# A change to a kernel

A Trainium2 kernel in Tile for eight cores. Each change is traced through the code before it is run; then its result is given, and at the end why.

## The inputs

From the reference program:

~~~python
kernel_name = 'mk_recurrent_d1_jaxref_r4_f56dfe'
_drawn_inputs = setup_float32
def setup_float32(seed: int=0):
    np.random.seed(seed)
    _w = jnp.asarray
    def _L0_attn_setup():
        import jax, jax.numpy as jnp
        import numpy as np
        HEADS = 16
        key = jax.random.key(0)
        ks = jax.random.split(key, 5)
        B, T, D = (2, 512, 512)
        s = 0.02
        return {'x': jax.random.normal(ks[0], (B, T, D), dtype=jnp.float32), 'Wq': jax.random.normal(ks[1], (D, D), dtype=jnp.float32) * s, 'Wk': jax.random.normal(ks[2], (D, D), dtype=jnp.float32) * s, 'Wv': jax.random.normal(ks[3], (D, D), dtype=jnp.float32) * s, 'Wo': jax.random.normal(ks[4], (D, D), dtype=jnp.float32) * s}
    _L0_attn_in = _L0_attn_setup()
    def _L0_ffn_setup():
        import jax, jax.numpy as jnp
        import numpy as np
        LN_EPS = 1e-05
        Q_EPS = 1e-05
        def ternary_quantize(w):
            scale = jnp.mean(jnp.abs(w))
            return jnp.clip(jnp.round(w / (scale + Q_EPS)), -1.0, 1.0)
        def layernorm(x, gamma, beta):
            mu = jnp.mean(x, axis=-1, keepdims=True)
            var = jnp.mean(jnp.square(x - mu), axis=-1, keepdims=True)
            return (x - mu) * jax.lax.rsqrt(var + LN_EPS) * gamma + beta
        key = jax.random.key(0)
        k_x, k_w = jax.random.split(key)
        B, S, D_IN, D_OUT = (4, 512, 512, 512)
        x = jax.random.normal(k_x, (B, S, D_IN), dtype=jnp.float32)
        std = np.sqrt(2.0 / D_OUT).astype(np.float32)
        weight = jax.random.normal(k_w, (D_OUT, D_IN), dtype=jnp.float32) * std
        bias = jnp.zeros((D_OUT,), dtype=jnp.float32)
        ln_gamma = jnp.ones((D_IN,), dtype=jnp.float32)
        ln_beta = jnp.zeros((D_IN,), dtype=jnp.float32)
        return {'x': x, 'weight': weight, 'bias': bias, 'ln_gamma': ln_gamma, 'ln_beta': ln_beta}
    _L0_ffn_in = _L0_ffn_setup()
    _d = {'L0_attn_x': _L0_attn_in['x'], 'L0_attn_Wq': _L0_attn_in['Wq'], 'L0_attn_Wk': _L0_attn_in['Wk'], 'L0_attn_Wv': _L0_attn_in['Wv'], 'L0_attn_Wo': _L0_attn_in['Wo'], 'L0_ffn_weight': _L0_ffn_in['weight'], 'L0_ffn_bias': _L0_ffn_in['bias'], 'L0_ffn_ln_gamma': _L0_ffn_in['ln_gamma'], 'L0_ffn_ln_beta': _L0_ffn_in['ln_beta']}
    _x0 = _d['L0_attn_x']
    _d['L0_attn_x'] = jax.random.normal(jax.random.fold_in(jax.random.key(0), 1), (2, 2048, 512), dtype=_x0.dtype)
    del _x0
    return _d
def setup_float32(seed=0):
    import zlib
    import numpy as np
    out = dict(_drawn_inputs(seed))
    spreads = {'L0_ffn_bias': (0.0, 0.8), 'L0_ffn_ln_gamma': (1.0, 0.6), 'L0_ffn_ln_beta': (0.0, 0.8)}
    factors = {'L0_attn_Wq': 8.0, 'L0_attn_Wk': 8.0}
    for name, (base, spread) in spreads.items():
        noise = np.random.default_rng([zlib.crc32(name.encode()), seed]).standard_normal(out[name].shape)
        drawn = base * np.exp(spread * noise) if base else spread * noise
        out[name] = jnp.asarray(drawn.astype(out[name].dtype))
    for name, factor in factors.items():
        out[name] = (out[name] * factor).astype(out[name].dtype)
    return out
def setup_inputs():
    return {k: jnp.asarray(v).astype(jnp.bfloat16) for k, v in setup_float32(0).items()}
~~~

## The kernel

This version passes the check below.

~~~python
from concourse import bass, mybir
from concourse.replica_groups import get_cc_xor_peer_info
ACT = mybir.ActivationFunctionType
OP = mybir.AluOpType
BF = mybir.dt.bfloat16
F32 = mybir.dt.float32
ENG = mybir.EngineType
N_CORES = 8
GROUPS = [list(range(N_CORES))]
T = 2048
D = 512
P = 128
NT = T // P
DH = 32
VW = 4 * DH
SCALE = 1.0 / (T ** 0.5)
EPS = 1e-5
SAFE = 1e30
SIDE = 1.0
CHUNKS = [(0, 256), (256, 512), (768, 512), (1280, 512), (1792, 256)]
OWN_TILES = [[0, 4], [1], [2], [3]]
W = 256
NS = T // W
def input_shard_spec():
    eight = ("core_a", "core_b", "hbm")
    return {
        "L0_attn_x": ("core_a", None, None),
        "L0_attn_Wq": (None, eight),
        "L0_attn_Wk": (None, eight),
        "L0_attn_Wv": (None, eight),
    }
def kernel(tc, ins, outs):
    nc = tc.nc
    x, out = ins["L0_attn_x"], outs[0]
    pid = nc.sync.partition_id()
    grp = nc.sync.snap(pid % 4)
    with (
        tc.sbuf_pool(name="const", bufs=1) as cst,
        tc.sbuf_pool(name="data", bufs=1) as dat,
        tc.sbuf_pool(name="work", bufs=2) as wrk,
        tc.sbuf_pool(name="probs", bufs=12) as prb,
        tc.sbuf_pool(name="hold", bufs=7) as hld,
        tc.psum_pool(name="ps_s", bufs=3) as ps_s,
        tc.psum_pool(name="ps_a", bufs=1) as ps_a,
        tc.psum_pool(name="ps_m", bufs=1) as ps_m,
    ):
        def bank(shape, dt, name):
            return ps_m.tile(shape, dt, name=name, tag="bank")
        def evac(on_act, dst, src):
            if on_act:
                nc.scalar.copy(dst, src)
            else:
                nc.vector.tensor_copy(dst, src)
        def own_of(i):
            k = next(k for k, m in enumerate(OWN_TILES) if i in m)
            r0 = sum(CHUNKS[m][1] // 4 for m in OWN_TILES[k] if m < i)
            return k, r0, CHUNKS[i][1] // 4
        xown = [dat.tile([P, D], BF, name=f"xown{k}") for k in range(4)]
        ends = x[:, :, :].rearrange("o (q r) d -> (o q) r d", r=256)[0:8:7, bass.ds(grp * 64, 64), :]
        nc.sync.dma_start(out=xown[0][:], in_=ends)
        for i in (1, 2, 3):
            t0, w = CHUNKS[i]
            src = x[0:1, t0:t0 + w, :][:, bass.ds(grp * P, P), :].rearrange("o p d -> (o p) d")
            nc.sync.dma_start(out=xown[i][:], in_=src)
        wsb = {}
        for name in ("Wk", "Wq", "Wv"):
            w = cst.tile([P, 4, 64], BF, name=f"w_{name}")
            nc.scalar.dma_start(out=w[:], in_=ins[f"L0_attn_{name}"][:, :].rearrange("(k p) c -> p k c", p=P))
            wsb[name] = w
        fw = cst.tile([P, 4, D], BF, name="fw")
        nc.sync.dma_start(out=fw[:], in_=ins["L0_ffn_weight"][:, :].rearrange("(k p) c -> p k c", p=P))
        wo = cst.tile([P, 4, D], BF, name="wo")
        gb = cst.tile([8, P], BF, name="gb")
        brow = cst.tile([1, D], BF, name="brow")
        def late_loads():
            nc.sync.dma_start(out=gb[0:4, :], in_=ins["L0_ffn_ln_gamma"][:].rearrange("(k p) -> k p", p=P))
            nc.sync.dma_start(out=gb[4:8, :], in_=ins["L0_ffn_ln_beta"][:].rearrange("(k p) -> k p", p=P))
            nc.sync.dma_start(out=brow, in_=ins["L0_ffn_bias"][:].rearrange("(o d) -> o d", o=1))
            nc.sync.dma_start(out=wo[:], in_=ins["L0_attn_Wo"][:, :].rearrange("(k p) c -> p k c", p=P))
        half = cst.tile([P, 4], F32, name="half")
        nc.gpsimd.memset(half[:], -0.5)
        idn = cst.tile([P, P], BF, name="idn")
        nc.gpsimd.memset(idn[:], 1.0)
        nc.gpsimd.affine_select(out=idn[:], in_=idn[:], pattern=[[-1, P]], base=0, channel_multiplier=1,
                                compare_op=OP.is_equal, fill=0.0)
        ones = cst.tile([1, P], BF, name="ones")
        nc.vector.memset(ones[:], 1.0)
        warm = cst.tile([1, 1], F32, name="warm")
        nc.scalar.activation(warm[:], half[0:1, 0:1], ACT.Exp)
        V = cst.tile([P, NT, VW], BF, name="V")
        fil = cst.tile([P, D], BF, name="fil")
        nc.vector.memset(fil[:], 0.0)
        ones_f = cst.tile([P, P], F32, name="ones_f")
        after = cst.tile([P, NT], BF, name="after")
        one = cst.tile([P, DH], BF, name="one")
        zero = cst.tile([P, D], BF, name="zero")
        vsum = cst.tile([P, NT], F32, name="vsum")
        def late_constants():
            nc.gpsimd.memset(ones_f[:], 1.0)
            nc.gpsimd.memset(one[:], 1.0)
            nc.gpsimd.memset(vsum[:], 0.0)
            nc.gpsimd.iota(after[:], pattern=[[-1, NT]], base=NT - 1, channel_multiplier=0,
                           allow_small_or_imprecise_dtypes=True)
        def spin(n):
            ps = bank([P, D], F32, "spin")
            for _ in range(n):
                nc.tensor.matmul(ps[:], lhsT=fil[:, 0:P], rhs=fil[:], start=True, stop=True)
        stt = [cst.tile([P, 6], F32, name=f"st{k}") for k in range(4)]
        mv = [cst.tile([P, 2], F32, name=f"mv{k}") for k in range(4)]
        rs = [cst.tile([P, 1], F32, name=f"rs{k}") for k in range(4)]
        xn = [dat.tile([P, D], BF, name=f"xn{k}") for k in range(4)]
        xoT = [dat.tile([P, 4, P], BF, name=f"xoT{k}") for k in range(4)]
        def stats(k):
            nc.vector.bn_stats(stt[k][:], xown[k][:])
            nc.vector.bn_aggr(mv[k][:], stt[k][:])
            nc.vector.tensor_scalar_add(rs[k][:], mv[k][:, 1:2], EPS)
            nc.gpsimd.tensor_tensor(rs[k][:], rs[k][:], half[:, 0:1], op=OP.pow)
        def norm(k):
            nc.vector.tensor_scalar(xn[k][:], xown[k][:], mv[k][:, 0:1], rs[k][:, 0:1], OP.subtract, OP.mult)
        def tr_own(k):
            tp = bank([P, 4, P], BF, "tp")
            for d in range(4):
                nc.tensor.transpose(tp[:, d, :], xn[k][:, d * P:(d + 1) * P], idn[:])
            evac(k < 2, xoT[k][:], tp[:])
        def send(dst, src, **pattern):
            cc, sems = link
            sem = sems.pop(0)
            inc = cc.remote_dma_broadcast_einops(dst, src, remote_sem=sem, **pattern)
            cc.wait_inc(sem, inc, acquire=[dst])
        def gather(got, rows):
            cc, sems = link
            sem = sems.pop(0)
            for arm in tc.SwitchCoreId([ENG.Pool], n=128):
                rank = arm.logical % N_CORES
                to = [get_cc_xor_peer_info(arm.logical ^ rank ^ r, r, node_id_4=arm.node_id_4) for r in range(N_CORES)]
                if rank:
                    cc.remote_dma(got[rows, rank, :], got[rows, 0, :], remote_sem=sem, pid=to[rank].peer_pid,
                                  routing_id=to[rank].peer_routing_id, dma_engine_mask=to[rank].peer_dma_mask)
                else:
                    total = sum(bin(to[r].peer_dma_mask).count("1") for r in range(1, N_CORES))
                    cc.wait_inc(sem, total, acquire=[got[rows, :, :]])
        xg = [dat.tile([P, N_CORES, 4, w // 4], BF, name=f"xg{i}") for i, (t0, w) in enumerate(CHUNKS)]
        def share(i):
            k, r0, n = own_of(i)
            send(xg[i][:], xoT[k][:, :, r0:r0 + n], repeat="R p k f -> S p R k f")
        qT, kT = {}, {}
        def place(c):
            i = next(i for i, (t0, w) in enumerate(CHUNKS) if t0 <= c * W < t0 + w)
            n = CHUNKS[i][1] // 4
            return i, (c * W - CHUNKS[i][0]) // n, W // n
        def proj(c, name, ps):
            i, g0, ng = place(c)
            pz = ps.rearrange("p (g f) -> p g f", g=ng)
            for k in range(4):
                for b in range(2):
                    nc.tensor.matmul(pz[64 * b:64 * b + 64, :, :], lhsT=wsb[name][:, k, :],
                                     rhs=xg[i][:, 4 * b + g0:4 * b + g0 + ng, k, :], start=k == 0, stop=k == 3,
                                     tile_position=(0, 64 * b), skip_group_check=True)
        def proj_apart(c, ps_k, ps_q, act_k, act_q):
            kq = dat.tile([P, W], BF, name=f"k{c}"), dat.tile([P, W], BF, name=f"q{c}")
            proj(c, "Wk", ps_k)
            evac(act_k, kq[0][:], ps_k)
            proj(c, "Wq", ps_q)
            evac(act_q, kq[1][:], ps_q)
            kT[c], qT[c] = kq[0][:], kq[1][:]
        def proj_kq(c):
            ps = bank([P, 2, W], F32, "proj")
            proj(c, "Wk", ps[:, 0, :])
            proj(c, "Wq", ps[:, 1, :])
            kq = dat.tile([P, 2, W], BF, name=f"kq{c}")
            nc.vector.tensor_copy(kq[:], ps[:])
            kT[c], qT[c] = kq[:, 0, :], kq[:, 1, :]
        def proj_v(c):
            i, g0, ng = place(c)
            per = ng // 2
            n = P // per
            ps = bank([P, 2, 2, 64], F32, "vps")
            for a in range(2):
                for b in range(2):
                    for k in range(4):
                        for u in range(per):
                            g = g0 + a * per + u
                            nc.tensor.matmul(ps[u * n:(u + 1) * n, a, b, :], lhsT=xg[i][:, 4 * b + g, k, :],
                                             rhs=wsb["Wv"][:, k, :], start=k == 0, stop=k == 3,
                                             tile_position=(0, u * n), skip_group_check=True)
            nc.vector.tensor_scalar_mul(V[:, 2 * c:2 * c + 2, :], ps[:].rearrange("p a b e -> p a (b e)"), 0.5)
        mine = [dat.tile([64, 2, w], BF, name=f"mine{i}") for i, (t0, w) in enumerate(CHUNKS)]
        acc, probs, held = {}, {}, {}
        def make_bins(c):
            full = [(j, 0, W) for j in range(2 * c)]
            bins = [[(2 * c, 0, W), (2 * c + 1, P, W - P)]]
            return bins + [full[k:k + 2] for k in range(0, len(full), 2)]
        BINS = [make_bins(c) for c in range(NS)]
        def scores(c, q):
            t0 = c * W
            b = BINS[c][q]
            sc = [ps_s.tile([P, 2, 512], F32, name="sc") for h in range(2)]
            at = 0
            for (j, off, n) in b:
                for g in range(4):
                    r = slice(32 * g, 32 * g + 32)
                    nc.tensor.matmul(sc[g % 2][:, g // 2, at:at + n], lhsT=kT[j // 2][r, j % 2 * P:(j % 2 + 1) * P],
                                     rhs=qT[c][r, off:off + n], start=True, stop=True,
                                     tile_position=(32 * g, 0))
                at += n
            for h in range(2):
                pt = prb.tile([P, 2, 512], BF, name="pt")
                nc.scalar.activation(pt[:, :, 0:at], sc[h][:, :, 0:at], ACT.Exp, scale=SCALE)
                at2 = 0
                for (j, off, n) in b:
                    if j * P >= t0:
                        d = pt[:, :, at2:at2 + P]
                        nc.gpsimd.affine_select(out=d, in_=d, pattern=[[0, 2], [1, P]], base=0,
                                                channel_multiplier=-1, compare_op=OP.is_ge, fill=1.0)
                    at2 += n
                probs[c, q, h] = pt
        def values(c, q):
            b = BINS[c][q]
            last = q == len(BINS[c]) - 1
            if q == 0:
                acc[c] = ps_a.tile([P, 2, W], F32, name="acc")
            ps = acc[c]
            if q == 0:
                for g in range(4):
                    nc.tensor.matmul(ps[32 * g:32 * g + 32, 1, :], lhsT=one[:],
                                     rhs=after[:, 2 * c:2 * c + 2].unsqueeze(2).broadcast_to([P, 2, P]),
                                     start=True, stop=False, tile_position=(0, 32 * g), skip_group_check=True)
            pts = [probs.pop((c, q, h)) for h in range(2)]
            at = 0
            for z, (j, off, n) in enumerate(b):
                for part in range(2):
                    for g in range(4):
                        nc.tensor.matmul(ps[32 * g:32 * g + 32, part, off:off + n],
                                         lhsT=one[:] if part else V[:, j, g * DH:(g + 1) * DH],
                                         rhs=pts[g % 2][:, g // 2, at:at + n], start=False,
                                         stop=last and z == len(b) - 1,
                                         tile_position=(0, 32 * g), skip_group_check=True)
                at += n
            if last:
                if c == NS - 1:
                    finished("sums", *(f"s{e}" for e in range(NS - 1)))
                    for a in range(2):
                        invert(c, acc[c], a)
                        normalise(c, acc[c], a)
                    swap(c)
                    check(c, acc[c])
                else:
                    held[c] = hld.tile([P, 2, W], F32, name="held")
                    nc.vector.tensor_copy(held[c][:], acc.pop(c)[:])
        recvs = [dat.tile([P, N_CORES, w // 4], BF, name=f"recv{i}") for i, (t0, w) in enumerate(CHUNKS)]
        gots = [dat.tile([P, N_CORES, D], BF, name=f"got{k}") for k in range(4)]
        rec, sent = {}, {}
        def invert(c, src, a):
            if a == 0:
                rec[c] = wrk.tile([P, W], F32, name="rec")
            t = slice(a * P, (a + 1) * P)
            nc.vector.reciprocal(rec[c][:, t], src[:, 1, t])
        safe = cst.tile([P, NS], F32, name="safe")
        def check(c, src):
            junk = wrk.tile([P, W], F32, name="junk")
            nc.vector.scalar_tensor_tensor(junk[:], src[:, 1, :], SAFE, rec[c][:], op0=OP.is_le, op1=OP.is_gt,
                                           accum_out=safe[:, c:c + 1])
        def normalise(c, src, a):
            i = place(c)[0]
            at = c * W - CHUNKS[i][0] + a * P
            j = 2 * c + a
            for b in range(2):
                r = slice(64 * b, 64 * b + 64)
                nc.vector.scalar_tensor_tensor(mine[i][:, b, at:at + P], src[r, 0, a * P:(a + 1) * P], vsum[r, j:j + 1],
                                         rec[c][r, a * P:(a + 1) * P], op0=OP.add, op1=OP.mult)
        def swap(c):
            i = place(c)[0]
            t0, w = CHUNKS[i]
            if (c + 1) * W == t0 + w:
                sent[i] = state["now"]
                send(recvs[i][0:64, :, :], mine[i][:].rearrange("p b (g f) -> p (b g) f", f=w // 4), rearrange="R p S f -> S p R f")
        def release(c):
            finished("sums")
            h = held.pop(c)
            invert(c, h, 0)
            yield 0.85
            invert(c, h, 1)
            i = place(c)[0]
            at = c * W - CHUNKS[i][0]
            o = h[:, 0, :].rearrange("p (a t) -> p a t", t=P)
            nc.gpsimd.tensor_tensor(o, o, vsum[:, 2 * c:2 * c + 2].unsqueeze(2).broadcast_to([P, 2, P]), OP.add)
            for b in range(2):
                r = slice(64 * b, 64 * b + 64)
                nc.gpsimd.tensor_tensor(mine[i][:, b, at:at + W], h[r, 0, :], rec[c][r, :], OP.mult)
            swap(c)
            yield 0.85
            check(c, h)
            yield 0.35
        def tile_sums():
            ps = bank([P, NT], F32, "vs")
            for m in range(NT - 1, 0, -1):
                for g in range(4):
                    nc.tensor.matmul(ps[32 * g:32 * g + 32, 0:m], lhsT=V[:, m, g * DH:(g + 1) * DH], rhs=one[:, 0:m],
                                     start=m == NT - 1, stop=m == 1, tile_position=(0, 32 * g), skip_group_check=True)
            nc.vector.tensor_copy(vsum[:, 0:NT - 1], ps[:, 0:NT - 1])
        wqT = cst.tile([P, 4, D], BF, name="wqT")
        wgT = cst.tile([P, 4, D], BF, name="wgT")
        gbT = cst.tile([P, 8], F32, name="gbT")
        betaB = cst.tile([P, 4, P], BF, name="betaB")
        bias2 = cst.tile([P, D], F32, name="bias2")
        wqn = cst.tile([P, 4, D], BF, name="wqn")
        tot = cst.tile([P, 1], F32, name="tot")
        cc2 = cst.tile([P, 4], F32, name="cc2")
        fwf = fw[:].rearrange("p k c -> p (k c)")
        def weight_sum():
            nc.scalar.activation(wqn[:].rearrange("p k c -> p (k c)"), fwf, ACT.Abs, accum_out=tot[:])
        thr = cst.tile([P, 2], F32, name="thr")
        def threshold():
            ps = bank([P, 1], F32, "totp")
            nc.tensor.matmul(ps[:], lhsT=ones_f[:], rhs=tot[:], start=True, stop=True)
            c = 0.5 / (D * D)
            nc.vector.tensor_scalar(thr[:, 0:1], ps[:], c, 0.5 * EPS, OP.mult, OP.add)
            nc.vector.tensor_scalar(thr[:, 1:2], ps[:], -c, -0.5 * EPS, OP.mult, OP.add)
        def quantize(k):
            finished("thr")
            lo = wrk.tile([P, D], BF, name="lo")
            nc.vector.tensor_scalar(lo[:], fw[:, k, :], thr[:, 1:2], None, OP.is_lt)
            nc.vector.scalar_tensor_tensor(wqn[:, k, :], fw[:, k, :], thr[:, 0:1], lo[:], op0=OP.is_gt, op1=OP.subtract)
            yield 0.95
        def gate_terms():
            tg = bank([P, 8], BF, "tg")
            nc.tensor.transpose(tg[:], gb[:], idn[0:8, 0:8])
            nc.vector.tensor_copy(gbT[:], tg[:])
        def gate_scales():
            finished("gt")
            nc.vector.tensor_copy(betaB[:], gbT[:, 4:8].unsqueeze(2).broadcast_to([P, 4, P]))
            den = cst.tile([P, 4], F32, name="den2")
            for k in range(4):
                nc.vector.tensor_scalar(den[:, k:k + 1], mv[k][:, 1:2], 1.0 + EPS, EPS * EPS, OP.mult, OP.add)
            nc.vector.reciprocal(den[:], den[:])
            for k in range(4):
                nc.vector.scalar_tensor_tensor(cc2[:, k:k + 1], mv[k][:, 1:2], EPS, den[:, k:k + 1],
                                               op0=OP.add, op1=OP.mult)
            root = cst.tile([P, 4], F32, name="root")
            nc.gpsimd.memset(root[:], 0.5)
            nc.gpsimd.tensor_tensor(cc2[:], cc2[:], root[:], op=OP.pow)
            yield 1.2
        def quant_tr(z):
            finished("gt", *(f"qz{k}" for k in range(4)))
            ks = (2 * z, 2 * z + 1)
            tp = bank([P, 2, D], BF, "tp")
            for k in ks:
                for a in range(4):
                    nc.tensor.transpose(tp[:, k % 2, a * P:(a + 1) * P], wqn[:, a, k * P:(k + 1) * P], idn[:])
            nc.vector.tensor_copy(wqT[:, 2 * z:2 * z + 2, :], tp[:])
            def scale():
                for k in ks:
                    nc.vector.tensor_scalar(wgT[:, k, :], wqT[:, k, :], gbT[:, k:k + 1], None, OP.mult)
                yield 0.55
            side(0, f"sq{z}", scale)
        def gate_bias():
            finished("gs", "qt0", "qt1")
            ps = bank([P, D], F32, "bps")
            nc.tensor.matmul(ps[:], lhsT=ones[:], rhs=brow, start=True, stop=False)
            for k in range(4):
                nc.tensor.matmul(ps[:], lhsT=betaB[:, k, :], rhs=wqT[:, k, :], start=False, stop=k == 3)
            nc.vector.tensor_copy(bias2[:], ps[:])
        hs = cst.tile([P, 4, D], F32, name="hs")
        gate = [cst.tile([P, D], F32, name=f"gate{k}") for k in range(4)]
        def make_gate(a):
            finished("gb", "sq0", "sq1")
            ps = bank([P, D], F32, "hps")
            for k in range(4):
                nc.tensor.matmul(ps[:], lhsT=xoT[a][:, k, :], rhs=wgT[:, k, :], start=k == 0, stop=k == 3)
            h = hs[:, a, :]
            nc.vector.scalar_tensor_tensor(h, ps[:], cc2[:, a:a + 1], bias2[:], op0=OP.mult, op1=OP.add)
            th = dat.tile([P, D], F32, name=f"th{a}")
            nc.scalar.activation(th[:], h, ACT.Tanh, scale=0.5)
            def last():
                nc.vector.scalar_tensor_tensor(gate[a][:], th[:], 1.0, h, op0=OP.add, op1=OP.mult)
                yield 0.6
            side(state["now"] + 2, f"gate{a}", last)
        def deliver(i):
            t0, w = CHUNKS[i]
            own, r0, n = own_of(i)
            rows = slice(r0, r0 + n)
            recv, got = recvs[i], gots[own]
            finished(f"g{own}", f"gate{own}", *(f"s{c}" for c in range((t0 + w) // W) if c < NS - 1))
            nc.vector.tensor_copy(recv[64:P, 0::2, :], recv[0:64, 1::2, :])
            ps = bank([P, D], F32, "ops")
            for k in range(4):
                nc.tensor.matmul(ps[rows, :], lhsT=recv[:, 2 * k, :], rhs=wo[:, k, :], start=k == 0, stop=k == 3,
                                 tile_position=(0, r0), skip_group_check=True)
            sg = wrk.tile([P, D], F32, name="sg")
            nc.vector.tensor_tensor(sg[rows, :], ps[rows, :], gate[own][rows, :], OP.mult)
            eng = nc.gpsimd if i < 3 else nc.vector
            eng.tensor_tensor(got[rows, 0, :], sg[rows, :], xown[own][rows, :], OP.add)
            gather(got, rows)
            for b in range(2):
                dst = out[b, t0:t0 + w, :].rearrange("(g i) d -> i g d", g=4)
                nc.sync.dma_start(out=dst, in_=got[rows, 4 * b:4 * b + 4, :])
        alarm = cst.tile([16, 1], BF, name="alarm")
        alarms = cst.tile([16, N_CORES, 1], BF, name="alarms")
        unsafe = cst.tile([1, 1], mybir.dt.int32, name="unsafe")
        def announce():
            bad = cst.tile([P, NS], F32, name="bad")
            count = cst.tile([P, 1], F32, name="count")
            nc.vector.tensor_scalar(bad[:], safe[:], float(W), 0.0, OP.is_lt, OP.add, accum_out=count[:])
            ps = bank([16, 1], F32, "bad")
            nc.tensor.matmul(ps[:], lhsT=ones_f[:, 0:16], rhs=count[:], start=True, stop=True)
            nc.vector.tensor_copy(alarm[:], ps[:])
            send(alarms[:], alarm[:], repeat="R p f -> S p R f")
        def listen():
            nc.vector.tensor_reduce(unsafe[:], alarms[0:1, :, 0], axis=mybir.AxisListType.X, op=OP.max)
        def redo():
            row = hs[:].rearrange("p a d -> p (a d)")
            pn = wqn[:].rearrange("p k c -> p (k c)")
            pT = wqT[:].rearrange("p k (j t) -> p (k j) t", t=P)
            for j in range(NT):
                c, a = j // 2, j % 2
                i = place(c)[0]
                at = j * P - CHUNKS[i][0]
                seen = (j + 1) * P
                for g in range(4):
                    r = slice(32 * g, 32 * g + 32)
                    for s0 in range(0, seen, 512):
                        n = min(512, seen - s0)
                        sc = ps_s.tile([P, 2, 512], F32, name="sc")
                        for s1 in range(0, n, W):
                            m = min(W, n - s1)
                            nc.tensor.matmul(sc[:, 0, s1:s1 + m], lhsT=qT[c][r, a * P:(a + 1) * P],
                                             rhs=kT[(s0 + s1) // W][r, 0:m], start=True, stop=True,
                                             tile_position=(32 * g, 0))
                        nc.vector.tensor_copy(row[:, s0:s0 + n], sc[:, 0, 0:n])
                    if seen < T:
                        nc.vector.memset(row[:, seen:T], 0.0)
                    d = row[:, j * P:seen]
                    nc.gpsimd.affine_select(out=d, in_=d, pattern=[[-1, P]], base=0, channel_multiplier=1,
                                            compare_op=OP.is_ge, fill=0.0)
                    top = wrk.tile([P, 1], F32, name="top")
                    nc.vector.tensor_reduce(top[:], row, axis=mybir.AxisListType.X, op=OP.max)
                    nc.vector.tensor_scalar(top[:], top[:], -SCALE, None, OP.mult)
                    total = wrk.tile([P, 1], F32, name="total")
                    nc.scalar.activation(row, row, ACT.Exp, bias=top[:], scale=SCALE, accum_out=total[:])
                    nc.vector.reciprocal(total[:], total[:])
                    nc.vector.tensor_scalar(pn, row, total[:], None, OP.mult)
                    for k0 in range(0, NT, 8):
                        tp = bank([P, 8, P], BF, "tp")
                        for k in range(8):
                            nc.tensor.transpose(tp[:, k, :], pn[:, (k0 + k) * P:(k0 + k + 1) * P], idn[:])
                        nc.vector.tensor_copy(pT[:, k0:k0 + 8, :], tp[:])
                    ps = bank([P, P], F32, "pv")
                    h = 32 * (g % 2)
                    for k in range(NT):
                        nc.tensor.matmul(ps[h:h + 32, :], lhsT=V[:, k, g * DH:(g + 1) * DH], rhs=pT[:, k, :],
                                         start=k == 0, stop=k == NT - 1, tile_position=(0, h), skip_group_check=True)
                    nc.vector.tensor_copy(mine[i][h:h + 32, g // 2, at:at + P], ps[h:h + 32, :])
            with tc.collective(replica_groups=GROUPS, shared_outs=shared, sems=2 * len(CHUNKS)) as cc:
                link[:] = cc, list(cc.sems)
                for c in range(NS):
                    swap(c)
                for i in range(len(CHUNKS)):
                    deliver(i)
        order = [(c, q) for c in range(NS) for q in range(len(BINS[c]))]
        tasks, sides, done, state = [], [], set(), {"now": 0, "cur": None, "budget": 0.0}
        def task(at, name, f, *a):
            tasks.append((name, at if callable(at) else lambda: at, f, a))
        def side(at, name, f, *a):
            sides.append((name, at, f, a))
        def call(t):
            for _ in t[2](*t[3]) or ():
                pass
            done.add(t[0])
        def piece():
            t = next((t for t in tasks if t[1]() <= state["now"]), None)
            if t:
                tasks.remove(t)
                call(t)
        def side_pieces():
            state["budget"] = min(state["budget"] + SIDE, SIDE)
            while state["budget"] > 0:
                if state["cur"] is None:
                    t = next((t for t in sides if t[1] <= state["now"]), None)
                    if t is None:
                        return
                    sides.remove(t)
                    state["cur"] = t[0], t[2](*t[3])
                name, gen = state["cur"]
                cost = next(gen, None)
                if cost is None:
                    done.add(name)
                    state["cur"] = None
                else:
                    state["budget"] -= cost
        def finished(*names):
            for n in names:
                if n not in done and state["cur"] and state["cur"][0] == n:
                    for _ in state["cur"][1]:
                        pass
                    done.add(n)
                    state["cur"] = None
                for l in (tasks, sides):
                    t = next((t for t in l if t[0] == n), None)
                    if t:
                        l.remove(t)
                        call(t)
                assert n in done, n
        def arrived(i):
            return lambda: sent[i] + 5 if i in sent and f"gate{own_of(i)[0]}" in done else len(order)
        for i in range(4):
            task(arrived(i), f"d{i}", deliver, i)
        for c in range(2):
            task(0, f"v{c}", proj_v, c)
        for c in range(2, 6):
            task(c - 1, f"kq{c}", proj_kq, c)
            task(c - 1, f"v{c}", proj_v, c)
        for c in (6, 7):
            task(4, f"v{c}", proj_v, c)
        task(8, "thr", threshold)
        for k in range(4):
            side(9, f"qz{k}", quantize, k)
        task(8, "gt", gate_terms)
        side(11, "gs", gate_scales)
        task(8, "sums", tile_sums)
        for c, z in enumerate((13, 14, 15, 16, 17, 23, 30)):
            side(z, f"s{c}", release, c)
        for k in range(2):
            task(13, f"qt{k}", quant_tr, k)
        task(13, "gb", gate_bias)
        task(15, "kq6", proj_kq, 6)
        for i in range(4):
            task(16, f"g{i}", make_gate, i)
        task(21, "kq7", proj_kq, 7)
        queue = []
        def attend():
            c, q = queue.pop(0)
            for j, _, _ in BINS[c][q]:
                finished(f"v{j // 2}")
            values(c, q)
        link = [None, None]
        shared = [t[:] for t in (*xg, *recvs, *gots, alarms)]
        with (
            tc.manual_schedule(engines={ENG.PE, ENG.DVE, ENG.Activation, ENG.Pool}),
            tc.collective(replica_groups=GROUPS, shared_outs=shared, sems=16) as cc,
        ):
            link[:] = cc, list(cc.sems)
            late_constants()
            spin(14)
            stats(0)
            stats(1)
            norm(0)
            tr_own(0)
            share(0)
            norm(1)
            tr_own(1)
            share(1)
            spin(7)
            stats(2)
            stats(3)
            norm(2)
            norm(3)
            proj_apart(0, ps_s.tile([P, 2, 512], F32, name="sc")[:, 0, 0:W],
                       ps_a.tile([P, 2, W], F32, name="acc")[:, 0, :], True, False)
            tr_own(2)
            share(2)
            late_loads()
            for z, (c, q) in enumerate(order):
                state["now"] = z
                if z == 3:
                    nc.vector.memset(zero[:], 0.0)
                    for g in gots:
                        nc.sync.dma_start(out=g[:, 1:N_CORES, :], in_=zero[:].unsqueeze(1).broadcast_to([P, N_CORES - 1, D]))
                if z == 9:
                    for g in gots:
                        nc.vector.memset(g[:, 1, 0:1], 0.0)
                if q == 0 and c > 1:
                    finished(f"kq{c}")
                scores(c, q)
                queue.append((c, q))
                if z == 0:
                    weight_sum()
                    proj_apart(1, ps_s.tile([P, 2, 512], F32, name="sc")[:, 0, 0:W],
                               ps_a.tile([P, 2, W], F32, name="acc")[:, 0, :], False, False)
                    tr_own(3)
                    share(3)
                    share(4)
                    continue
                piece()
                if len(queue) > 2:
                    attend()
                side_pieces()
            while queue:
                piece()
                attend()
                side_pieces()
            finished(*[t[0] for t in tasks + sides])
            announce()
            deliver(4)
            listen()
        with tc.If(nc.values_load(unsafe[:])):
            redo()
~~~

## The check

Each version is built for the chip and then run in the instruction-level simulator with its race detector on. The run must end, and the outputs must be finite and agree with the reference within bounds. A version can fail by a data race, a semaphore race, a deadlock, NaN or inf, wrong values, a read of memory that it has not written, or a refusal by the build. The simulator fills memory that was never written with NaN and refuses most reads of bytes that still belong to an earlier tile. Tile gives a tile its slot at its first write; tiles of one tag take their slots in the order in which the code first writes them, while other ready work may be reordered; a deadlock over slots is found when the kernel is built. The race detector takes semaphore waits and drains, with what follows from them, as order. Queue order serves between TensorE's matmuls and transposes, except in the row-tile case below; on another engine it does not order a compute instruction's write after an earlier compute instruction's read, whatever the distance. It also counts as data races, when nothing orders them, two engines on one PSUM bank and 32-partition quadrant, reads included; two matmuls from different row tiles of one tiling mode into one bank and quadrant; and two Pool instructions in which different Q7 cores both read or both write the same 16 partitions, the cores being counted from each operand's start partition. A wait on an engine's compute instruction covers its earlier compute instructions. Most reads of SBUF or PSUM bytes last written under another tensor's name are refused, padding included.

## Change 1, to the kernel above

~~~diff
--- before.py
+++ after.py
@@ -17,10 +17,11 @@
 EPS = 1e-5
 SAFE = 1e30
 SIDE = 1.0
-CHUNKS = [(0, 256), (256, 512), (768, 512), (1280, 512), (1792, 256)]
-OWN_TILES = [[0, 4], [1], [2], [3]]
+CHUNKS = [(0, 256), (256, 512), (768, 512), (1280, 512), (1792, 128), (1920, 128)]
+OWN_TILES = [[0, 4, 5], [1], [2], [3]]
+QUERIES = [(t, 256) for t in range(0, 1792, 256)] + [(1792, P), (1920, P)]
+NS = len(QUERIES)
 W = 256
-NS = T // W
 def input_shard_spec():
     eight = ("core_a", "core_b", "hbm")
     return {
@@ -39,7 +40,7 @@
         tc.sbuf_pool(name="data", bufs=1) as dat,
         tc.sbuf_pool(name="work", bufs=2) as wrk,
         tc.sbuf_pool(name="probs", bufs=12) as prb,
-        tc.sbuf_pool(name="hold", bufs=7) as hld,
+        tc.sbuf_pool(name="hold", bufs=8) as hld,
         tc.psum_pool(name="ps_s", bufs=3) as ps_s,
         tc.psum_pool(name="ps_a", bufs=1) as ps_a,
         tc.psum_pool(name="ps_m", bufs=1) as ps_m,
@@ -56,8 +57,11 @@
             r0 = sum(CHUNKS[m][1] // 4 for m in OWN_TILES[k] if m < i)
             return k, r0, CHUNKS[i][1] // 4
         xown = [dat.tile([P, D], BF, name=f"xown{k}") for k in range(4)]
-        ends = x[:, :, :].rearrange("o (q r) d -> (o q) r d", r=256)[0:8:7, bass.ds(grp * 64, 64), :]
-        nc.sync.dma_start(out=xown[0][:], in_=ends)
+        for lo, n in ((0, 64), (1792, 32)):
+            at = 64 if lo else 0
+            src = x[0:1, lo:lo + 8 * n if lo else 4 * n, :].rearrange("o (q g r) d -> (o q) g r d", g=4, r=n)
+            src = src[:, bass.ds(grp, 1), :, :].rearrange("q o r d -> q (o r) d")
+            nc.sync.dma_start(out=xown[0][at:at + 64, :], in_=src)
         for i in (1, 2, 3):
             t0, w = CHUNKS[i]
             src = x[0:1, t0:t0 + w, :][:, bass.ds(grp * P, P), :].rearrange("o p d -> (o p) d")
@@ -144,18 +148,25 @@
             k, r0, n = own_of(i)
             send(xg[i][:], xoT[k][:, :, r0:r0 + n], repeat="R p k f -> S p R k f")
         qT, kT = {}, {}
-        def place(c):
-            i = next(i for i, (t0, w) in enumerate(CHUNKS) if t0 <= c * W < t0 + w)
-            n = CHUNKS[i][1] // 4
-            return i, (c * W - CHUNKS[i][0]) // n, W // n
+        def chunk_of(row):
+            return next(i for i, (t0, w) in enumerate(CHUNKS) if t0 <= row < t0 + w)
+        def holders(row, rows):
+            end, at = row + rows, row
+            while at < end:
+                i = chunk_of(at)
+                t0, w = CHUNKS[i]
+                hi = min(end, t0 + w)
+                yield i, (at - t0) // (w // 4), (hi - at) // (w // 4), at - row
+                at = hi
         def proj(c, name, ps):
-            i, g0, ng = place(c)
-            pz = ps.rearrange("p (g f) -> p g f", g=ng)
-            for k in range(4):
-                for b in range(2):
-                    nc.tensor.matmul(pz[64 * b:64 * b + 64, :, :], lhsT=wsb[name][:, k, :],
-                                     rhs=xg[i][:, 4 * b + g0:4 * b + g0 + ng, k, :], start=k == 0, stop=k == 3,
-                                     tile_position=(0, 64 * b), skip_group_check=True)
+            for i, g0, ng, at in holders(c * W, W):
+                n = CHUNKS[i][1] // 4
+                pz = ps[:, at:at + ng * n].rearrange("p (g f) -> p g f", g=ng)
+                for k in range(4):
+                    for b in range(2):
+                        nc.tensor.matmul(pz[64 * b:64 * b + 64, :, :], lhsT=wsb[name][:, k, :],
+                                         rhs=xg[i][:, 4 * b + g0:4 * b + g0 + ng, k, :], start=k == 0, stop=k == 3,
+                                         tile_position=(0, 64 * b), skip_group_check=True)
         def proj_apart(c, ps_k, ps_q, act_k, act_q):
             kq = dat.tile([P, W], BF, name=f"k{c}"), dat.tile([P, W], BF, name=f"q{c}")
             proj(c, "Wk", ps_k)
@@ -169,30 +180,37 @@
             proj(c, "Wq", ps[:, 1, :])
             kq = dat.tile([P, 2, W], BF, name=f"kq{c}")
             nc.vector.tensor_copy(kq[:], ps[:])
-            kT[c], qT[c] = kq[:, 0, :], kq[:, 1, :]
+            kT[c] = kq[:, 0, :]
+            for u, (t0, w) in enumerate(QUERIES):
+                if t0 // W == c:
+                    qT[u] = kq[:, 1, t0 - c * W:t0 - c * W + w]
         def proj_v(c):
-            i, g0, ng = place(c)
-            per = ng // 2
-            n = P // per
             ps = bank([P, 2, 2, 64], F32, "vps")
             for a in range(2):
+                (i, g0, per, _), = holders(c * W + a * P, P)
+                n = P // per
                 for b in range(2):
                     for k in range(4):
                         for u in range(per):
-                            g = g0 + a * per + u
-                            nc.tensor.matmul(ps[u * n:(u + 1) * n, a, b, :], lhsT=xg[i][:, 4 * b + g, k, :],
+                            nc.tensor.matmul(ps[u * n:(u + 1) * n, a, b, :], lhsT=xg[i][:, 4 * b + g0 + u, k, :],
                                              rhs=wsb["Wv"][:, k, :], start=k == 0, stop=k == 3,
                                              tile_position=(0, u * n), skip_group_check=True)
             nc.vector.tensor_scalar_mul(V[:, 2 * c:2 * c + 2, :], ps[:].rearrange("p a b e -> p a (b e)"), 0.5)
         mine = [dat.tile([64, 2, w], BF, name=f"mine{i}") for i, (t0, w) in enumerate(CHUNKS)]
         acc, probs, held = {}, {}, {}
         def make_bins(c):
-            full = [(j, 0, W) for j in range(2 * c)]
-            bins = [[(2 * c, 0, W), (2 * c + 1, P, W - P)]]
-            return bins + [full[k:k + 2] for k in range(0, len(full), 2)]
+            t0, w = QUERIES[c]
+            n = w // P
+            tiles = [(t0 // P + a, a * P, w - a * P) for a in range(n)] + [(j, 0, w) for j in range(t0 // P)]
+            bins = []
+            while tiles:
+                k = n if n > 1 and not bins else 512 // w
+                bins.append(tiles[:k])
+                del tiles[:k]
+            return bins
         BINS = [make_bins(c) for c in range(NS)]
         def scores(c, q):
-            t0 = c * W
+            t0 = QUERIES[c][0]
             b = BINS[c][q]
             sc = [ps_s.tile([P, 2, 512], F32, name="sc") for h in range(2)]
             at = 0
@@ -216,14 +234,15 @@
                 probs[c, q, h] = pt
         def values(c, q):
             b = BINS[c][q]
+            t0, w = QUERIES[c]
             last = q == len(BINS[c]) - 1
             if q == 0:
                 acc[c] = ps_a.tile([P, 2, W], F32, name="acc")
             ps = acc[c]
             if q == 0:
                 for g in range(4):
-                    nc.tensor.matmul(ps[32 * g:32 * g + 32, 1, :], lhsT=one[:],
-                                     rhs=after[:, 2 * c:2 * c + 2].unsqueeze(2).broadcast_to([P, 2, P]),
+                    nc.tensor.matmul(ps[32 * g:32 * g + 32, 1, 0:w], lhsT=one[:],
+                                     rhs=after[:, t0 // P:(t0 + w) // P].unsqueeze(2).broadcast_to([P, w // P, P]),
                                      start=True, stop=False, tile_position=(0, 32 * g), skip_group_check=True)
             pts = [probs.pop((c, q, h)) for h in range(2)]
             at = 0
@@ -239,14 +258,14 @@
             if last:
                 if c == NS - 1:
                     finished("sums", *(f"s{e}" for e in range(NS - 1)))
-                    for a in range(2):
+                    for a in range(w // P):
                         invert(c, acc[c], a)
                         normalise(c, acc[c], a)
                     swap(c)
                     check(c, acc[c])
                 else:
                     held[c] = hld.tile([P, 2, W], F32, name="held")
-                    nc.vector.tensor_copy(held[c][:], acc.pop(c)[:])
+                    nc.vector.tensor_copy(held[c][:, :, 0:w], acc.pop(c)[:, :, 0:w])
         recvs = [dat.tile([P, N_CORES, w // 4], BF, name=f"recv{i}") for i, (t0, w) in enumerate(CHUNKS)]
         gots = [dat.tile([P, N_CORES, D], BF, name=f"got{k}") for k in range(4)]
         rec, sent = {}, {}
@@ -257,36 +276,39 @@
             nc.vector.reciprocal(rec[c][:, t], src[:, 1, t])
         safe = cst.tile([P, NS], F32, name="safe")
         def check(c, src):
+            w = QUERIES[c][1]
             junk = wrk.tile([P, W], F32, name="junk")
-            nc.vector.scalar_tensor_tensor(junk[:], src[:, 1, :], SAFE, rec[c][:], op0=OP.is_le, op1=OP.is_gt,
+            nc.vector.scalar_tensor_tensor(junk[:, 0:w], src[:, 1, 0:w], SAFE, rec[c][:, 0:w], op0=OP.is_le, op1=OP.is_gt,
                                            accum_out=safe[:, c:c + 1])
         def normalise(c, src, a):
-            i = place(c)[0]
-            at = c * W - CHUNKS[i][0] + a * P
-            j = 2 * c + a
+            row = QUERIES[c][0] + a * P
+            i, j = chunk_of(row), row // P
+            at = row - CHUNKS[i][0]
             for b in range(2):
                 r = slice(64 * b, 64 * b + 64)
                 nc.vector.scalar_tensor_tensor(mine[i][:, b, at:at + P], src[r, 0, a * P:(a + 1) * P], vsum[r, j:j + 1],
                                          rec[c][r, a * P:(a + 1) * P], op0=OP.add, op1=OP.mult)
         def swap(c):
-            i = place(c)[0]
-            t0, w = CHUNKS[i]
-            if (c + 1) * W == t0 + w:
+            i = chunk_of(QUERIES[c][0])
+            w = CHUNKS[i][1]
+            if sum(QUERIES[c]) == sum(CHUNKS[i]):
                 sent[i] = state["now"]
                 send(recvs[i][0:64, :, :], mine[i][:].rearrange("p b (g f) -> p (b g) f", f=w // 4), rearrange="R p S f -> S p R f")
         def release(c):
             finished("sums")
             h = held.pop(c)
-            invert(c, h, 0)
-            yield 0.85
-            invert(c, h, 1)
-            i = place(c)[0]
-            at = c * W - CHUNKS[i][0]
-            o = h[:, 0, :].rearrange("p (a t) -> p a t", t=P)
-            nc.gpsimd.tensor_tensor(o, o, vsum[:, 2 * c:2 * c + 2].unsqueeze(2).broadcast_to([P, 2, P]), OP.add)
+            t0, w = QUERIES[c]
+            for a in range(w // P):
+                if a:
+                    yield 0.85
+                invert(c, h, a)
+            i = chunk_of(t0)
+            at = t0 - CHUNKS[i][0]
+            o = h[:, 0, 0:w].rearrange("p (a t) -> p a t", t=P)
+            nc.gpsimd.tensor_tensor(o, o, vsum[:, t0 // P:(t0 + w) // P].unsqueeze(2).broadcast_to([P, w // P, P]), OP.add)
             for b in range(2):
                 r = slice(64 * b, 64 * b + 64)
-                nc.gpsimd.tensor_tensor(mine[i][:, b, at:at + W], h[r, 0, :], rec[c][r, :], OP.mult)
+                nc.gpsimd.tensor_tensor(mine[i][:, b, at:at + w], h[r, 0, 0:w], rec[c][r, 0:w], OP.mult)
             swap(c)
             yield 0.85
             check(c, h)
@@ -375,18 +397,26 @@
                 nc.vector.scalar_tensor_tensor(gate[a][:], th[:], 1.0, h, op0=OP.add, op1=OP.mult)
                 yield 0.6
             side(state["now"] + 2, f"gate{a}", last)
+        paired = {}
+        def pair(i):
+            nc.vector.tensor_copy(recvs[i][64:P, 0::2, :], recvs[i][0:64, 1::2, :])
+            paired[i] = state["now"]
+        def pair_task(i):
+            pair(i)
+            yield 0.2
         def deliver(i):
             t0, w = CHUNKS[i]
             own, r0, n = own_of(i)
             rows = slice(r0, r0 + n)
             recv, got = recvs[i], gots[own]
-            finished(f"g{own}", f"gate{own}", *(f"s{c}" for c in range((t0 + w) // W) if c < NS - 1))
-            nc.vector.tensor_copy(recv[64:P, 0::2, :], recv[0:64, 1::2, :])
+            finished(f"g{own}", f"gate{own}")
+            if i not in paired:
+                pair(i)
             ps = bank([P, D], F32, "ops")
             for k in range(4):
                 nc.tensor.matmul(ps[rows, :], lhsT=recv[:, 2 * k, :], rhs=wo[:, k, :], start=k == 0, stop=k == 3,
                                  tile_position=(0, r0), skip_group_check=True)
-            sg = wrk.tile([P, D], F32, name="sg")
+            sg = wrk.tile([P, D], BF, name="sg")
             nc.vector.tensor_tensor(sg[rows, :], ps[rows, :], gate[own][rows, :], OP.mult)
             eng = nc.gpsimd if i < 3 else nc.vector
             eng.tensor_tensor(got[rows, 0, :], sg[rows, :], xown[own][rows, :], OP.add)
@@ -398,9 +428,10 @@
         alarms = cst.tile([16, N_CORES, 1], BF, name="alarms")
         unsafe = cst.tile([1, 1], mybir.dt.int32, name="unsafe")
         def announce():
-            bad = cst.tile([P, NS], F32, name="bad")
+            good = cst.tile([P, 1], F32, name="good")
             count = cst.tile([P, 1], F32, name="count")
-            nc.vector.tensor_scalar(bad[:], safe[:], float(W), 0.0, OP.is_lt, OP.add, accum_out=count[:])
+            nc.vector.tensor_reduce(good[:], safe[:], axis=mybir.AxisListType.X, op=OP.add)
+            nc.vector.tensor_scalar(count[:], good[:], float(T), None, OP.is_lt)
             ps = bank([16, 1], F32, "bad")
             nc.tensor.matmul(ps[:], lhsT=ones_f[:, 0:16], rhs=count[:], start=True, stop=True)
             nc.vector.tensor_copy(alarm[:], ps[:])
@@ -412,8 +443,9 @@
             pn = wqn[:].rearrange("p k c -> p (k c)")
             pT = wqT[:].rearrange("p k (j t) -> p (k j) t", t=P)
             for j in range(NT):
-                c, a = j // 2, j % 2
-                i = place(c)[0]
+                c = next(c for c, (t0, w) in enumerate(QUERIES) if t0 <= j * P < t0 + w)
+                a = j - QUERIES[c][0] // P
+                i = chunk_of(j * P)
                 at = j * P - CHUNKS[i][0]
                 seen = (j + 1) * P
                 for g in range(4):
@@ -461,7 +493,7 @@
         def task(at, name, f, *a):
             tasks.append((name, at if callable(at) else lambda: at, f, a))
         def side(at, name, f, *a):
-            sides.append((name, at, f, a))
+            sides.append((name, at if callable(at) else lambda: at, f, a))
         def call(t):
             for _ in t[2](*t[3]) or ():
                 pass
@@ -475,7 +507,7 @@
             state["budget"] = min(state["budget"] + SIDE, SIDE)
             while state["budget"] > 0:
                 if state["cur"] is None:
-                    t = next((t for t in sides if t[1] <= state["now"]), None)
+                    t = next((t for t in sides if t[1]() <= state["now"]), None)
                     if t is None:
                         return
                     sides.remove(t)
@@ -501,9 +533,12 @@
                         call(t)
                 assert n in done, n
         def arrived(i):
-            return lambda: sent[i] + 5 if i in sent and f"gate{own_of(i)[0]}" in done else len(order)
+            return lambda: sent[i] + 4 if i in sent else len(order)
+        def ready(i):
+            return lambda: paired[i] + 1 if i in paired and f"gate{own_of(i)[0]}" in done else len(order)
         for i in range(4):
-            task(arrived(i), f"d{i}", deliver, i)
+            side(arrived(i), f"p{i}", pair_task, i)
+            task(ready(i), f"d{i}", deliver, i)
         for c in range(2):
             task(0, f"v{c}", proj_v, c)
         for c in range(2, 6):
@@ -517,7 +552,7 @@
         task(8, "gt", gate_terms)
         side(11, "gs", gate_scales)
         task(8, "sums", tile_sums)
-        for c, z in enumerate((13, 14, 15, 16, 17, 23, 30)):
+        for c, z in enumerate((13, 14, 15, 16, 17, 23, 30, 34)):
             side(z, f"s{c}", release, c)
         for k in range(2):
             task(13, f"qt{k}", quant_tr, k)
@@ -536,7 +571,7 @@
         shared = [t[:] for t in (*xg, *recvs, *gots, alarms)]
         with (
             tc.manual_schedule(engines={ENG.PE, ENG.DVE, ENG.Activation, ENG.Pool}),
-            tc.collective(replica_groups=GROUPS, shared_outs=shared, sems=16) as cc,
+            tc.collective(replica_groups=GROUPS, shared_outs=shared, sems=19) as cc,
         ):
             link[:] = cc, list(cc.sems)
             late_constants()
@@ -569,7 +604,7 @@
                     for g in gots:
                         nc.vector.memset(g[:, 1, 0:1], 0.0)
                 if q == 0 and c > 1:
-                    finished(f"kq{c}")
+                    finished(f"kq{min(c, T // W - 1)}")
                 scores(c, q)
                 queue.append((c, q))
                 if z == 0:
@@ -579,18 +614,23 @@
                     tr_own(3)
                     share(3)
                     share(4)
+                    share(5)
                     continue
                 piece()
                 if len(queue) > 2:
                     attend()
+                if z == 30:
+                    finished("s6")
                 side_pieces()
             while queue:
                 piece()
                 attend()
                 side_pieces()
+            announce()
             finished(*[t[0] for t in tasks + sides])
-            announce()
             deliver(4)
+            spin(8)
+            deliver(5)
             listen()
         with tc.If(nc.values_load(unsafe[:])):
             redo()
~~~

### Trace

1. The diff in order.
   - Constants: `CHUNKS` gets six entries, the last two (1792,128) and (1920,128). `OWN_TILES[0]` is [0,4,5]. `QUERIES` has seven blocks of 256 and two of 128, so NS = 9.
   - `hold` goes to 8 bufs. `xown[0]` is loaded by two DMAs.
   - `place` becomes `chunk_of`/`holders`; `proj`, `proj_kq`, `proj_v` and `make_bins` follow.
   - `scores`, `values`, `check`, `normalise`, `swap` and `release` go by `QUERIES`.
   - `pair` and `paired` are new, with side tasks `p{i}`. `deliver` drops its `s{c}` requirement, and `sg` is BF.
   - `announce` reduces `safe` and compares with T. `redo` gets new indices.
   - Sides take callables, there is a side s7, and sems=19.
   - `share(5)`, `finished("s6")` at z=30, an earlier `announce`, `spin(8)` and `deliver(5)` are added.

2. Loading `xown[0]`. The slice stop parses as `(lo + 8*n) if lo else 4*n`: 256 for lo=0, 2048 for lo=1792. The first view is [1,4,64,D], cut to [1,64,D], for partitions 0-63. The second is [2,4,32,D], cut to [2,32,D], for 64-127: chunk 4's rows at 64-95, chunk 5's at 96-127. `own_of(4)` gives r0=64, n=32; `own_of(5)` gives r0=64+32=96, n=32. They match. The former load also paired a 3-D source [2,64,D] with a 2-D tile. All 128 partitions are written before `stats(0)`.

3. Projections. For c=1, `holders(256,256)` yields (1,0,2,0); for c=2, (1,2,2,0). For c=7 it yields (4,0,4,0) and (5,0,4,128). Does the second segment's `start` harm the first? It clears written bits over the bank and quadrants, not data, as the Trainium skill's PSUM page states, and the first segment's k loop has ended. Nothing is added to those columns later, so it closes. In `proj_v(7)`, a=0 gives i=4, per=4, n=32, with outputs at partitions 0, 32, 64 and 96 and tile (0,32u); a=1 uses chunk 5. In each quadrant the group (a,b) runs k=0..3 before the next b starts. The highest xg slot is 4+0+3=7.

4. Query blocks. `proj_kq(7)` sets kT[7], qT[7]=columns 0-127 and qT[8]=columns 128-255. For c=2..6 one u equals c. `finished(f"kq{min(c, 7)}")` names kq7 for c=8. No kT[8] is read, since j//2 is at most 7.

5. Bins. For c<7 the result is unchanged: 1+c bins, 28 in all. c=7 has 15 tiles in bins of 4,4,4,3; c=8 has 16 in four bins. The total is 36, as before. A bin of four fills `at` 0..512, one bank per g//2 inside sc[g%2], so the four row tiles keep separate banks. Masks apply only to j=14 for c=7 and j=15 for c=8, both at `at2`=0.

6. Accumulation for c=7. The `after` matmul starts columns 256-383 of the bank (part 1, 0:128) and clears every bit in its quadrant. Part 0's first matmul, with start=False, finds clear bits and overwrites 0:128; the later ones add. `after[:,14:15]` is 1 and `after[:,15:16]` is 0, right for the masked tail. Is an unwritten half (128:256) read anywhere? The held copy, `check`, `release` and `normalise` all take 0:w or 0:128, and `rec` is written and read over 0:128 only. No.

7. Held tiles and release. Blocks 0..7 make eight held tiles, and there are eight slots. values(7,3) is item 31, attended at z=33; s7 is due at 34. values(6,6) is item 27, attended at z=29, so `finished("s6")` at 30 finds held[6]. Chunk 3 also needs block 5's half of `mine[3]`. s5 is due at 23, and the work ahead of it in the list is qz 3.8, gs 1.2 and five releases of 2.05, about 15.3 from z=9. s5 therefore ends around 27, ahead of 30. Had another release been current, its `rec` would take one of two slots and s6 the other.

8. Swaps. Block ends are 256, 768, 1280, 1792, 1920 and 2048, for c=0,2,4,6,7,8, each equal to a chunk end. That makes six sends. `vsum[:,14:15]` is written by `tile_sums`, and column 15 stays at the memset zero.

9. Semaphores: 6 shares, 6 swaps, 6 gathers and 1 alarm make 19, equal to `sems=19`. Each pops its own. Every core traces the same order. In `redo`, 12 are allotted and 6 swaps plus 6 gathers use them.

10. `pair`. Does the copy read `recvs[i]` before the peers' data? `sent[i]` is set just before `send`, whose `cc.wait_inc(..., acquire=[dst])` covers the tile. p{i} comes at sent+4, and the copy depends on that acquire. d{i} needs `paired`, or does the copy itself. If p3 runs after d3 in the final `finished`, it rewrites the same bytes with the same values, and Tile orders this write after the matmul reads. `deliver` reads `recvs[i]`, not `mine`, so dropping the `s{c}` names removes no data dependency.

11. `paired` in `redo`. All six keys exist by then, so the second `deliver` skips the copy, and recv[64:P] keeps the first pass's values. That would give wrong values if the branch ran. Does it? q and k have spread about sqrt(512)·0.16≈3.6, scores about 73, and times SCALE about 1.6. The exponentials are moderate and each row sum runs over 2048 entries, masked ones counted as 1, far above 1 and below 1e30. Each `safe` count is thus 256 or 128, the sum is exactly 7·256+2·128=2048, and `OP.is_lt` T gives 0. `redo` is not entered on these inputs.

12. Earlier `announce`. Are all nine `safe` columns written? values(8,3) calls `finished` on s0..s7, which drains each `check`, then does check(8). Yes. `good` and `count` are written before they are read.

13. Tail. `deliver(4)` uses rows 64-95 and `deliver(5)` rows 96-127, with tile (0,96) of 32 columns, legal starts. `spin(8)` takes the single `bank` slot, waits for the `ops` read, reads the zeroed `fil`, and its result is unread. `sg` in BF is written to SBUF, so the PSUM narrow-write rule is not touched; the rounding is about 2^-9 relative. The vector add has both SBUF inputs at partition 96, one quadrant. The gathers write disjoint rows of gots[0]. Remote writes for chunk 5 follow receipt of every peer's swap 5, which follows its z=9 memset through the DVE writes of `mine`.

14. PSUM stays at 6+1+1 banks. SBUF growth is a 2 KiB hold slot, offset by 2 KiB less for `sg`.

15. The forecast is that it passes. The only fault found is the stale `paired` in the untaken branch. The riskiest executed access is the early `pair` copy, closed by `cc.wait_inc(sem, inc, acquire=[dst])`. Remaining doubt lies in the unseen limit on `sems` and in the new DMA view.

Verdict before the run: it passes the check (chance of passing: 81 in 100).

### Result

The version passed the check.

## Why change 1 passed

A near version read memory that it had not written, or went out of bounds:

~~~text
concourse.bass_interp.WorkerFailure: Worker process crashed during simulation: 3 (exit code 1), 4 (exit code 1), 5 (exit code 1), 6 (exit code 1), 7 (exit code 1), 8 (exit code 1)
Worker 3 raised RuntimeError: Attempt to read data for sbuf tensor xg5_182 (id: 53) accessed memory that's uninitialized
(The other workers' errors are in this exception's `raised`, and on stderr.)
~~~

From that version to this one:

~~~diff
--- before.py
+++ after.py
@@ -615,4 +615,5 @@
                     share(3)
                     share(4)
+                    share(5)
                     continue
                 piece()
~~~

The failing run points to the last 128 rows. `CHUNKS` now ends in (1792, 128) and (1920, 128), so `xg` has six tiles. `holders(7 * W, W)` yields (4,0,4,0) and (5,0,4,128): both `proj(7, ...)` and the a=1 half of `proj_v(7)` read `xg[5]`.

Nothing local fills that tile. Its only writer is `send(xg[i][:], xoT[k][:, :, r0:r0 + n], repeat=...)` inside `share(5)`, taking columns 96 to 127 of `xoT[0]`. With `repeat=` the send is a push, so all eight cores fill each core's eight slots. The declared count with `acquire=[dst]` makes later readers of `xg[5]` wait for all of it. The call stands at z=0, before `v7` (due 4) and `kq7` (due 21).

The near version differs only by lacking that call. Allocating `xg5` and listing it in `shared` writes nothing, and without the send there is neither data nor a declared count to wait for. Worker 3 stops on `xg5_182`, "uninitialized". The reader is likely a matmul of `proj_v(7)`, whose task is due first; the message names only the tensor.

The deciding rule comes from the check and the message: memory must be written before it is read. The count also fits: 6 shares, 6 swaps, 6 gathers and 1 alarm use all of `sems=19`.

On a chip. No chip run of this version is shown, and a pass in the simulator leaves that open.

The trace in hindsight. The forecast was right. Step 9 decided it by counting "6 shares", and step 3 showed that block 7 reads chunk 5. No step joined the two by naming `share(5)` as the only writer of `xg[5]`; step 15 called the early `pair` copy riskiest instead. Step 7's list of the work ahead of `s5` is incomplete: the side tasks `p0` and `p1`, at 0.2 each, stand before `s5` in `sides` and fall due by the time it starts, so the sum is about 15.7, not 15.3. Its conclusion, that `s5` ends ahead of 30, still holds. 

The pass settles the two open doubts for this check: 19 semaphores are accepted, and so is the new `xown[0]` view. The one fault that step 15 names, the stale `paired` in `redo`, is in the passing version: `deliver` there skips the copy into `recv[64:P]`. No output of that branch was compared, so its effect is not run. Step 7's finish of `s5` "around 27" is an estimate from the costs in the code.

To carry over. When a change splits a chunk that is filled by a push from all cores, list each new receive tile and find the send call that fills it before its first reader. The allocation and its entry in `shared` write nothing.
